# A change to a kernel

A Trainium2 kernel in raw Bass. Each change is traced through the code before it is run; then its result is given, and at the end why.

## The inputs

The reference program's inputs, by name, type and shape:

~~~text
x: float32 [8, 256, 512]
fside_S2_0: float32 [256]
ctx_2048: float32 [8, 256, 512]
L0_attn_w_qkv: float32 [1536, 512]
L0_attn_w_proj: float32 [512, 512]
L0_xattn_k: float32 [32, 512]
L0_ffn_gate: float32 [8, 512]
L0_ffn_expert_bias: float32 [8]
L0_ffn_w1: float32 [8, 256, 512]
L0_ffn_w2: float32 [8, 512, 256]
L0_ffn_w3: float32 [8, 256, 512]
L0_ffn_shared_w1: float32 [256, 512]
L0_ffn_shared_w2: float32 [512, 256]
L0_ffn_shared_w3: float32 [256, 512]
~~~

## The kernel

This version passes the check below. Parts that the changes do not touch are left out, as marked.

~~~python
from contextlib import ExitStack
import concourse.bass as bass
from concourse import mybir
from concourse.alu_op_type import AluOpType as ALU
F32 = mybir.dt.float32
F32R = mybir.dt.float32r
BF16 = mybir.dt.bfloat16
U32 = mybir.dt.uint32
I32 = mybir.dt.int32
ACT = mybir.ActivationFunctionType
AX = mybir.AxisListType
P = 128
B, N, D = 8, 256, 512
HEADS, DH = 16, 32
SCALE = float(DH) ** -0.5
MASKED = -9.0e15
FH, FI = 32, 8
E_N, HID = 8, 256
TOK = B * N
TILES = TOK // P
TB = N // P
C = D // P
HG, G = 4, 4
# ... lines 24 to 28 left out
GT = 4
KB = 1024
GROUPS = TILES // GT
TOP = 2
REGION = TOK // P
SLOTS = TOP * TILES + E_N - 1
REGIONS = E_N * REGION + E_N
ROW = D // 2 + 1
ZPAD = ROW
RING = 12
# ... lines 39 to 44 stand in the diff
    def begin(self, round_):
        self.base, self.k = round_ * self.per, 0
    def done(self, instruction):
        instruction.then_inc(self.sem, 1)
        self.k += 1
    def wait(self, apart=None):
        self.engine.wait_ge(self.sem, self.base + self.k)
        if apart is not None:
# ... lines 53 to 90 left out
def decoder_layer(nc, x, skip, ctx_t, wqkv_t, wproj_t, kpad, gate_t, ebias, w13_t, w2_t, sw13_t, sw2_t, out):
    stack = ExitStack()
    with stack:
# ... lines 94 to 99 left out
        x1 = at("x1", 32, [P, TILES, D], F32)
        x1T = at("x1T", 64, [P, C, TOK], F32)
        convT = at("convT", 96, [P, C, TOK], F32)
# ... lines 103 to 154 left out
        x2T = [at("x2T%d" % a, 8 * a, [P, C, GT * P], F32) for a in range(2)]
        x2Tl = [at("x2Tl%d" % a, 8 * a, [P, C, GT * P], F32R) for a in range(2)]
        x2Th = [at("x2Th%d" % a, 16 + 8 * a, [P, C, GT * P], F32R) for a in range(2)]
# ... lines 158 to 177 left out
        weight = part(GROUPS * TOP * GT)
# ... lines 179 to 198 left out
        dest = at("dest", 200.75, [P, GROUPS * GT * TOP], F32)
# ... lines 200 to 214 left out
        def bank(i):
            return ps[:, i, :]
# ... lines 217 to 240 left out
        kv_ready, kvh_ready, kvl_dve, kvl_pool, conv_ready, prod_ready, red_ready, filtered = (sem(n) for n in (
            "kv_ready", "kvh_ready", "kvl_dve", "kvl_pool", "conv_ready", "prod_ready", "red_ready", "filtered"))
        skstep, skprod_ready, wskip_ready, skip_ready = (sem(n) for n in (
            "skstep", "skprod_ready", "wskip_ready", "skip_ready"))
        w13_in, w2_in, sw_in, gate_in = (sem(n) for n in ("w13_in", "w2_in", "sw_in", "gate_in"))
        tables_made = sem("tables_made")
        cT_ready, cres_ready, cvar_ready, crstd_ready, cnmr_ready, x2_ready = (sem(n) for n in (
            "cT_ready", "cres_ready", "cvar_ready", "crstd_ready", "cnmr_ready", "x2_ready"))
        x2T_ready, x2T_copied, x2Th_copied, x2Tl_ready, sw13h_ready, sw13l_ready = (sem(n) for n in (
            "x2T_ready", "x2T_copied", "x2Th_copied", "x2Tl_ready", "sw13h_ready", "sw13l_ready"))
        logits_ready, gates_ready, chosen_ready, weight_ready, rank_ready, slots_ready = (sem(n) for n in (
            "logits_ready", "gates_ready", "chosen_ready", "weight_ready", "rank_ready", "slots_ready"))
        sh_a_ready, sh_sig, sh_silu, sh_b_ready, hs_ready = (sem(n) for n in (
            "sh_a_ready", "sh_sig", "sh_silu", "sh_b_ready", "hs_ready"))
        rows_ready, dest_ready, xs_zeroed, schedule_ready, y_row_ready = (sem(n) for n in (
            "rows_ready", "dest_ready", "xs_zeroed", "schedule_ready", "y_row_ready"))
        scattered = [sem("scattered%d" % a) for a in range(RING // TOP)]
# ... lines 258 to 261 left out
        sum_ready, y2_ready, yvar_ready, yrstd_ready, ynmr_ready, out_ready = (sem(n) for n in (
            "sum_ready", "y2_ready", "yvar_ready", "yrstd_ready", "ynmr_ready", "out_ready"))
        stored = [sem("stored%d" % a) for a in range(4)]
# ... lines 265 to 274 stand in the diff
            n %= RING
            return xrow_a[:, n, :] if n < 9 else xrow_b[:, n - 9, :]
        def early_bank(pos):
            return bank((0, 1, 2, LOGITS)[pos % 4])
        LOGITS, RANK = 6, 7
        EARLY = 6
        COUNTS = GROUPS * GT * E_N
        def xsT_bank(s):
            return bank_bf(s % 2)[:, 0:D]
        def up_bank(s):
            return bank(2 + s % 2)
        def hT_bank(s):
            return bank_bf(4 + s % 2 * 3)[:, 0:HID]
        def down_bank(s):
            return bank(5 + s % 2)
        def sum_bank(pos):
            return bank(pos % 4 if pos < EARLY else 4 + (pos - EARLY + 3) % 4)
# ... lines 292 to 320 left out
        CHUNK = 13
# ... lines 322 to 326 left out
        def _(sp):
            xv = x.rearrange("(t p) d -> p t d", p=P)
            sp.dma_start(x1[:, 0:TB, :], xv[:, 0:TB, :]).then_inc(x_first, 16)
# ... lines 330 to 333 left out
            sp.dma_start(x1[:, TB:TILES, :], xv[:, TB:TILES, :]).then_inc(x_rest, 16)
            sp.dma_start(ctxT[:, :, :], ctx_t.rearrange("(c p) t -> p c t", p=P)).then_inc(ctx_in, 16)
            sp.dma_start(skipb[:, :], bass.AP(skip.tensor, skip.offset, [[0, P], [1, FH * FI]])).then_inc(skip_in, 16)
# ... lines 337 to 341 left out
            row = D + P - 1
            sp.dma_start(toep_dram, bass.AP(k_dram.tensor, k_dram.offset + P - 1,
                                            [[row, 2 * FH], [-1, P], [1, D]])).then_inc(toep_made, 16)
# ... lines 345 to 357 left out
            rows = loaded(mybir.EngineType.SP, rowtab, 0, CHUNK, REGIONS - 1)
# ... lines 359 to 389 left out
        def _(pool):
# ... lines 391 to 405 left out
            def skip_term(j, w):
                for t in range(TB):
                    pool.wait_ge(w_free[w.side("x1T", t)], w.after("x1T", t))
                cols = ds(j * N, N)
# ... lines 410 to 445 left out
            def build_kv(h, s, reused):
# ... lines 447 to 449 left out
                for mc in (0, 2):
                    rows = slice(mc * B, (mc + 2) * B)
# ... lines 452 to 455 left out
            def low_part(h, s):
# ... lines 457 to 459 left out
                nc.gpsimd.tensor_tensor(kvl[:, s, mc, :], kv[:, s, mc, :], kvh[:, s, mc, :].bitcast(F32),
                                        ALU.subtract).then_inc(kvl_pool, 1)
            def add_filter(h, s):
# ... lines 463 to 466 left out
                nc.gpsimd.tensor_tensor(filter_cols(convT, h), filter_cols(convT, h), red[:, s, :, :],
                                        ALU.add).then_inc(conv_ready, 1)
# ... lines 469 to 473 left out
            def load_experts(dst, src, e0, e1, sem_):
                pool.dma_start(dst[:, e0:e1, :, :].rearrange("p e c o -> p (e c) o"),
                               src[e0:e1].rearrange("e (c p) o -> p (e c) o", p=P)).then_inc(sem_, 16)
# ... lines 477 to 489 left out
            for h in range(FH - 4, FH - 2):
                filter_step(h, h % 2, None, False)
            def lower_sw13(c):
                pool.wait_ge(sw13h_ready, c // 2 + 1)
                nc.gpsimd.tensor_tensor(sw13l[:, c:c + 2, :], sw13[:, c:c + 2, :], sw13h[:, c:c + 2, :].bitcast(F32),
                                        ALU.subtract).then_inc(sw13l_ready, 1)
            nc.gpsimd.tensor_copy(onesb[:, :], ones[:, :]).then_inc(tables_made, 1)
            nc.gpsimd.memset(earlier_ones[:, :], 1.0).then_inc(const_step, 1)
            nc.gpsimd.memset(lower8[:, :, :], 1.0).then_inc(const_step, 1)
            for table, step in ((iota8, 1), (iota_region, REGION * P), (iota_tile, P), (iota_slot, 1)):
                nc.gpsimd.iota(table[:, :], pattern=[[step, table.shape[1]]], base=0, channel_multiplier=0,
                               allow_small_or_imprecise_dtypes=True).then_inc(tables_made, 1)
            nc.gpsimd.iota(dest[:, :], pattern=[[TOP * P, TB], [TOP * N, B], [1, TOP]], base=1, channel_multiplier=TOP,
                           allow_small_or_imprecise_dtypes=True).then_inc(tables_made, 1)
            nc.gpsimd.iota(spare_row[:, :], pattern=[[P, SLOTS]], base=1 + TOP * TOK, channel_multiplier=1,
                           allow_small_or_imprecise_dtypes=True).then_inc(tables_made, 1)
            pool.wait_ge(const_step, 8)
            nc.gpsimd.affine_select(out=earlier_ones[:, :], in_=earlier_ones[:, :], compare_op=ALU.is_ge, fill=0.0,
                                    base=-1, pattern=[[1, P]], channel_multiplier=-1).then_inc(tables_made, 1)
            nc.gpsimd.affine_select(out=lower8[:, :, :], in_=lower8[:, :, :], compare_op=ALU.is_ge, fill=0.0,
                                    base=0, pattern=[[1, E_N], [-1, E_N]], channel_multiplier=0).then_inc(tables_made, 1)
            for h in range(FH - 3, FH - 1):
                add_filter(h, h % 2)
            lower_sw13(0)
            lower_sw13(2)
            def root2(g):
                pool.wait_ge(cvar_ready, g + 1)
# ... lines 517 to 527 stand in the diff
                    pool.wait_ge(slots_ready, g + 1)
                    pool.wait_ge(rows_ready, n + 1)
                    col = (g * TOP + k) * GT + i
                    nc.gpsimd.indirect_dma_start(
                        slot_dram.rearrange("r p d -> (r p) d"),
                        bass.IndirectOffsetOnAxis(ap=slots[:, col:col + 1], axis=0),
# ... lines 534 to 556 stand in the diff
                nc.gpsimd.indirect_dma_start(
                    y_dram, bass.IndirectOffsetOnAxis(ap=y_row[:, s % 8:s % 8 + 1], axis=0),
                    slot_y[:, s % 4, :].bitcast(F32), None).then_inc(ys_placed[s % 4], 16)
# ... lines 560 to 564 left out
            for pos in range(TILES):
                root3(pos)
        @block.scalar
        def _(act):
# ... lines 569 to 574 left out
            def round_weights(n):
                act.wait_ge(wrounded, n + 1)
                if n < 3:
                    cols = slice(n * D, (n + 1) * D)
                    nc.scalar.activation(wqkv[:, :, cols], wstage[:, :, cols], ACT.Copy,
                                         bias=-MAGIC).then_inc(wq_ready, 1)
                else:
                    nc.scalar.activation(wproj[:, :, :], pstage[:, :, :], ACT.Copy, bias=-MAGIC).then_inc(wq_ready, 1)
# ... lines 583 to 596 left out
            def pT_copy(b, w, h):
                side = w.side("pT", h)
                act.wait_ge(pT_ready, b * HEADS + h + 1)
                nc.scalar.activation(probsT[:, h % G, :], bank(WORK[side])[:, 0:3 * P],
                                     ACT.Copy).then_inc(w_free[side], 1)
            def front_copies(i, w):
                side = w.side("xqT", 0)
                act.wait_ge(xqT_ready, i + 1)
                nc.scalar.activation(xqT[:, :, :], bank_bf(WORK[side]).rearrange("p (c n) -> p c n", c=C),
                                     ACT.Copy).then_inc(w_free[side], 1)
                side = w.side("rs", 0)
                act.wait_ge(rs_ready, i + 1)
                nc.scalar.activation(rowscale[:, :], bank(WORK[side])[:, 0:N], ACT.Copy).then_inc(w_free[side], 1)
            def values(i, w):
                for t in range(TB):
                    side = w.side("v", t)
                    act.wait_ge(v_ready, i * TB + t + 1)
                    nc.scalar.activation(vS[:, t, :], bank(WORK[side]), ACT.Copy,
                                         scale=xinv[:, t:t + 1]).then_inc(w_free[side], 1)
            def attnT_copy(b, half_):
                act.wait_ge(pv_done, b * HEADS + (half_ + 1) * 2 * G)
                nc.scalar.activation(attnT[:, 2 * half_:2 * half_ + 2, :],
                                     bank(OUT).rearrange("p (g n) -> p g n", g=2),
                                     ACT.Copy).then_inc(attnT_copied, 1)
# ... lines 621 to 670 left out
            nc.scalar.activation(kfh[:, :], kf[:, :], ACT.Copy).then_inc(kh_ready, 1)
# ... lines 672 to 682 left out
            def upper_part(h, s):
                for mc in (slice(0, 2), slice(2, 3)):
                    act.wait_ge(kv_ready, h * 2 + mc.start // 2 + 1)
                    nc.scalar.activation(kvh[:, s, mc, :], kv[:, s, mc, :], ACT.Copy).then_inc(kvh_ready, 1)
# ... lines 687 to 689 left out
            nc.scalar.activation(x1[:, (B - 1) * TB:B * TB, :], xn[:, :, :], ACT.Copy).then_inc(x1_stored, 1)
            with act.Fori(1, FH // 2) as r:
                for s in range(2):
                    upper_part(r * 2 + s, s)
            act.wait_ge(sw_in, 32)
            for c in (0, 2):
                nc.scalar.activation(sw13h[:, c:c + 2, :], sw13[:, c:c + 2, :], ACT.Copy).then_inc(sw13h_ready, 1)
            def normalise2(g):
                act.wait_ge(cnmr_ready, g + 1)
                for i in range(GT):
                    row = x1[:, ORDER[g * GT + i], :]
                    nc.scalar.activation(row, row, ACT.Identity, bias=cnmr[g % 2][:, i:i + 1],
                                         scale=crstd[g % 2][:, i:i + 1]).then_inc(x2_ready, 1)
            def x2T_copy(g, i):
                pos = g * GT + i
                if pos == 0:
                    act.wait_ge(prod_ready, FH)
# ... lines 707 to 718 stand in the diff
                act.wait_ge(sh_a_ready, g * 2 + hc + 1)
                if g == 0 and hc == 0:
                    act.wait_ge(red_ready, FH)
# ... lines 722 to 755 stand in the diff
                    act.wait_ge(h_ready, s - 2)
                nc.scalar.activation(silu[:, s % 3, :], up_bank(s)[:, 0:HID], ACT.Silu).then_inc(silu_ready, 1)
            def y_copy(s):
# ... lines 759 to 761 left out
                nc.scalar.activation(slot_y[:, s % 4, :], down_bank(s), ACT.Copy).then_inc(y_ready, 1)
            def hT_copy(s):
# ... lines 764 to 766 left out
                nc.scalar.activation(hT[:, s % 3, :, :].rearrange("p c n -> p (c n)"), hT_bank(s),
                                     ACT.Copy).then_inc(hT_copied, 1)
# ... lines 769 to 775 left out
            def normalise3(pos):
# ... lines 777 to 779 left out
                nc.scalar.activation(orow[:, pos % 4, :], y2[:, pos % 4, :], ACT.Identity, bias=ynmr[pos % 4],
                                     scale=yrstd[pos % 4]).then_inc(out_ready, 1)
            for pos in range(TILES):
                normalise3(pos)
        @block.vector
        def _(dve):
# ... lines 786 to 796 left out
            def quantise_rows(src, sc, qf, q, st, ready):
# ... lines 798 to 802 left out
                nc.vector.tensor_scalar(q[:, :, :], qf[:, :, :], MAGIC, 127.0, ALU.subtract,
                                        ALU.min).then_inc(ready, 1)
# ... lines 805 to 983 left out
            def tile_normalise(t):
# ... lines 985 to 991 left out
                nc.vector.tensor_scalar(vare[:, t:t + 1], mv[:, 2 * t + 1:2 * t + 2], LN_EPS, None,
                                        ALU.add).then_inc(var_ready, 1)
                en.end()
            def tile_normalise_end(t):
                dve.wait_ge(rstd_ready, B + t)
                nc.vector.tensor_scalar(xn[:, t, :], resid[:, t, :], mv[:, 2 * t:2 * t + 1], rstd[:, t:t + 1],
                                        ALU.subtract, ALU.mult).then_inc(xn_ready, 1)
# ... lines 999 to 1002 left out
            def low_parts(h, s):
                dve.wait_ge(kvh_ready, h * 2 + 1)
                nc.vector.tensor_tensor(kvl[:, s, 0:2, :], kv[:, s, 0:2, :],
                                        kvh[:, s, 0:2, :].bitcast(F32), ALU.subtract).then_inc(kvl_dve, 1)
            def reduce_filter(h, s, more):
# ... lines 1008 to 1010 left out
                nc.vector.tensor_tensor(
                    prod[:, :].rearrange("p (n j i) -> p n j i", n=CB, i=FI),
                    ps[:, s * C:(s + 1) * C, :].rearrange("p c (b j i) -> p (c b) j i", b=B, i=FI),
                    over_i(filter_cols(ctxT, h)), ALU.mult).then_inc(prod_ready, 1)
                dve.wait_ge(prod_ready, h + 1)
                if not (isinstance(h, int) and h < 2):
                    dve.wait_ge(conv_ready, h - 1)
# ... lines 1018 to 1021 left out
            def last_skip_term(t):
                n = B - 1 + t + 1
                cols, per = slice((B - 1) * N + t * P, (B - 1) * N + (t + 1) * P), P // FI
                sums = wskip.rearrange("p (c h) -> p c h", c=C)[:, :, t * per:(t + 1) * per]
                dve.wait_ge(w_free[epilogue.side("x1T", t)], epilogue.after("x1T", t))
                nc.vector.tensor_tensor(convT[:, :, cols], x1T[:, :, cols], ctxT[:, :, cols], ALU.mult).then_inc(skstep, 1)
                dve.wait_ge(skstep, n)
                nc.vector.tensor_tensor(convT[:, :, cols], convT[:, :, cols],
# ... lines 1030 to 1033 left out
                nc.vector.reduce_sum(sums, convT[:, :, cols].rearrange("p c (h i) -> p c h i", i=FI),
                                     axis=AX.X).then_inc(wskip_ready, 1)
                dve.wait_ge(wskip_ready, n)
                nc.vector.tensor_tensor(convT[:, :, cols].rearrange("p c (h i) -> p c h i", i=FI),
                                        ctxT[:, :, cols].rearrange("p c (h i) -> p c h i", i=FI),
# ... lines 1039 to 1047 left out
            with dve.Fori(1, FH // 2 - 1) as r:
                for s in range(2):
                    reduce_filter(r * 2 + s, s, True)
            reduce_filter(FH - 2, (FH - 2) % 2, False)
            dve.wait_ge(gate_in, 32)
            dve.wait_ge(tables_made, 9)
            fr = Count(dve, front_step)
            def residual2(g, i):
# ... lines 1056 to 1062 stand in the diff
                fr.wait()
                for i in range(GT):
                    fr.done(nc.vector.bn_aggr(cmv[g % 2][:, 2 * i:2 * i + 2], cstats[g % 2][:, 6 * i:6 * i + 6]))
                fr.wait()
                nc.vector.tensor_scalar(cvare[g % 2], cmv[g % 2].rearrange("p (t k) -> p t k", k=2)[:, :, 1], LN_EPS, None,
                                        ALU.add).then_inc(cvar_ready, 1)
            def shift2(g):
                dve.wait_ge(crstd_ready, g + 1)
                nc.vector.scalar_tensor_tensor(cnmr[g % 2], cmv[g % 2].rearrange("p (t k) -> p t k", k=2)[:, :, 0], -1.0,
                                               crstd[g % 2], ALU.mult, ALU.mult).then_inc(cnmr_ready, 1)
            def by_expert(a, n):
                return a.rearrange("p (n e) -> p n e", n=n)
            def choose(g):
                dve.wait_ge(gates_ready, g + 1)
                fr.done(nc.vector.tensor_tensor(by_expert(biased, GT), by_expert(scores[g % 2], GT),
                                                biasb[:, :].unsqueeze(1).to_broadcast([P, GT, E_N]), ALU.add))
                fr.wait()
                for i in range(GT):
                    cols = slice(i * E_N, (i + 1) * E_N)
                    fr.done(nc.vector.max(top8[:, cols], biased[:, cols]))
                fr.wait()
                for i in range(GT):
                    cols = slice(i * E_N, (i + 1) * E_N)
                    fr.done(nc.vector.max_index(idx8[:, cols], top8[:, cols], biased[:, cols]))
                fr.wait()
                fr.done(nc.vector.tensor_copy(idxf.rearrange("p (k i) -> p k i", k=TOP),
                                              idx8[:, :].rearrange("p (i k) -> p k i", i=GT)[:, 0:TOP, :]))
                fr.wait()
                fr.done(nc.vector.tensor_tensor(by_expert(onehot, TOP * GT),
                                                iota8[:, :].unsqueeze(1).to_broadcast([P, TOP * GT, E_N]),
                                                idxf.unsqueeze(2).to_broadcast([P, TOP * GT, E_N]), ALU.is_equal))
                fr.wait()
                fr.done(nc.vector.tensor_tensor(chosen[:, g, :], onehot[:, 0:GT * E_N], onehot[:, GT * E_N:], ALU.add))
                fr.done(nc.vector.tensor_tensor(picked.rearrange("p (k n) -> p k n", k=TOP),
                                                onehot.rearrange("p (k n) -> p k n", k=TOP),
                                                scores[g % 2].unsqueeze(1).to_broadcast([P, TOP, GT * E_N]), ALU.mult))
                fr.wait()
                with nc.allow_low_precision("counts up to 4, exact in bf16"):
                    nc.vector.reduce_sum(chosen_sum[:, g, :], chosen[:, g, :].rearrange("p (i e) -> p e i", i=GT),
                                         axis=AX.X).then_inc(chosen_ready, 1)
                nc.vector.reduce_sum(weight[:, g * TOP * GT:(g + 1) * TOP * GT], by_expert(picked, TOP * GT),
                                     axis=AX.X).then_inc(weight_ready, 1)
            def place(g):
                dve.wait_ge(weight_ready, g + 1)
                dve.wait_ge(rank_ready, g + 1)
                cols = slice(g * GT * E_N, (g + 1) * GT * E_N)
                fr.done(nc.vector.tensor_tensor(by_expert(slot8, GT), by_expert(bank(RANK)[:, cols], GT),
                                                iota_region[:, :].unsqueeze(1).to_broadcast([P, GT, E_N]), ALU.add))
                fr.wait()
                fr.done(nc.vector.tensor_tensor(picked.rearrange("p (k n) -> p k n", k=TOP),
                                                onehot.rearrange("p (k n) -> p k n", k=TOP),
                                                slot8.unsqueeze(1).to_broadcast([P, TOP, GT * E_N]), ALU.mult))
                fr.wait()
                fr.done(nc.vector.reduce_sum(slotf, by_expert(picked, TOP * GT), axis=AX.X))
                fr.wait()
                nc.vector.tensor_copy(slots[:, g * TOP * GT:(g + 1) * TOP * GT], slotf).then_inc(slots_ready, 1)
            def shared_hidden(g, hc):
                n = g * 2 + hc + 1
                dve.wait_ge(sh_sig, n)
                nc.vector.tensor_tensor(sig[:, hc, :], sig[:, hc, :], shared_bank(g, hc, 0), ALU.mult).then_inc(sh_silu, 1)
                dve.wait_ge(sh_silu, n)
                dve.wait_ge(sh_b_ready, n)
                nc.vector.tensor_tensor(hsT[:, hc, g * GT * P:(g + 1) * GT * P], sig[:, hc, :], shared_bank(g, hc, 1),
                                        ALU.mult).then_inc(hs_ready, 1)
            def schedule():
                counts = bank(RANK)[:, COUNTS:COUNTS + E_N]
                fr.done(nc.vector.tensor_tensor(by_expert(over, E_N), counts.unsqueeze(2).to_broadcast([P, E_N, REGION]),
                                                iota_tile[:, :].unsqueeze(1).to_broadcast([P, E_N, REGION]), ALU.is_gt))
                fr.wait()
                fr.done(nc.vector.reduce_sum(n_tiles, by_expert(over, E_N), axis=AX.X))
                fr.wait()
                fr.done(nc.vector.tensor_tensor(by_expert(upto, E_N), lower8[:, :, :],
                                                n_tiles.unsqueeze(1).to_broadcast([P, E_N, E_N]), ALU.mult))
                fr.wait()
                fr.done(nc.vector.reduce_sum(n_upto, by_expert(upto, E_N), axis=AX.X))
                fr.wait()
                fr.done(nc.vector.tensor_tensor(by_expert(done8, SLOTS), n_upto.unsqueeze(1).to_broadcast([P, SLOTS, E_N]),
                                                iota_slot[:, :].unsqueeze(2).to_broadcast([P, SLOTS, E_N]), ALU.is_le))
                fr.wait()
                fr.done(nc.vector.reduce_sum(expert, by_expert(done8, SLOTS), axis=AX.X))
                fr.done(nc.vector.tensor_tensor(by_expert(done_n, SLOTS), by_expert(done8, SLOTS),
                                                n_tiles.unsqueeze(1).to_broadcast([P, SLOTS, E_N]), ALU.mult))
                fr.wait()
                nc.vector.tensor_scalar(exptab[:, 0:SLOTS], expert, E_N - 1.0, None, ALU.min).then_inc(schedule_ready, 1)
                fr.done(nc.vector.reduce_sum(gone, by_expert(done_n, SLOTS), axis=AX.X))
                fr.wait()
                fr.done(nc.vector.tensor_tensor(within, iota_slot[:, :], gone, ALU.subtract))
                fr.wait()
                nc.vector.scalar_tensor_tensor(rowtab[:, 0:SLOTS], expert, float(REGION), within, ALU.mult,
                                               ALU.add).then_inc(schedule_ready, 1)
            for i in range(GT):
                residual2(0, i)
# ... lines 1155 to 1178 stand in the diff
                nc.vector.tensor_tensor(row, early_bank(pos), row, ALU.add).then_inc(early_added, 1)
            def xsT_copy(s):
                dve.wait_ge(xsT_ready, s + 1)
# ... lines 1182 to 1191 left out
            def y_rows(s):
# ... lines 1193 to 1198 left out
                nc.vector.tensor_tensor(y_row[:, s % 8:s % 8 + 1], spare[:, s % 8:s % 8 + 1], mark,
                                        ALU.add).then_inc(y_row_ready, 1)
# ... lines 1201 to 1206 left out
            def residual3(pos):
# ... lines 1208 to 1210 left out
                nc.vector.tensor_tensor(y2[:, pos % 4, :], sum_bank(pos), x1[:, ORDER[pos], :],
                                        ALU.add).then_inc(y2_ready, 1)
# ... lines 1213 to 1217 left out
                nc.vector.tensor_scalar(yvare[pos % 4], ymv[pos % 4][:, 1:2], LN_EPS, None, ALU.add).then_inc(yvar_ready, 1)
# ... lines 1219 to 1228 left out
        def _(pe):
# ... lines 1230 to 1271 left out
            def score(b, p, w):
# ... lines 1273 to 1280 left out
                for t in (1, 0):
                    lo, hi = (0, P) if t == 0 else (P, 3 * P)
                    for g in range(k0, k1):
                        rows = slice(g * DH, (g + 1) * DH)
# ... lines 1285 to 1299 left out
            def weigh(p, w):
# ... lines 1301 to 1303 left out
                for k in range(3):
                    for h in hs:
                        g, cols = h % G, slice(h * DH, (h + 1) * DH)
# ... lines 1307 to 1394 left out
            with pe.Fori(1, B - 1) as b:
# ... lines 1396 to 1400 left out
                transpose_oq(B - 1, t, epilogue)
                project(t, epilogue)
# ... lines 1403 to 1409 stand in the diff
                    if hh % 2 == 0:
                        pe.wait_ge(toep_in[q], r * 32 + 32)
                    if hh >= 2 or not first:
                        pe.wait_ge(prod_ready, h - 1)
                    for lc in range(C):
                        if lc == 0:
                            pe.wait_ge(kvl_dve, h + 1)
                        if lc == 2:
# ... lines 1418 to 1423 stand in the diff
                                last = nc.tensor.matmul(bank(s * C + lc), toep[:, q, hh % 2, part, block_],
                                                        moving[:, s, mc, :], start=mc == 0 and n == 0,
                                                        stop=mc == lc and n == 2)
                    last = nc.tensor.matmul(bank(s * C + C - 1), diag_t[:, q, hh % 2, :], kv[:, s, C - 1, :],
# ... lines 1428 to 1455 stand in the diff
                if g > 0:
                    pe.wait_ge(gates_ready, g)
                for i in range(GT):
                    pe.wait_ge(x2T_copied, g * GT + i + 1)
                    for c in range(C):
# ... lines 1461 to 1483 stand in the diff
                        last.then_inc(ready, 1)
            def rank(g):
                pe.wait_ge(chosen_ready, g + 1)
                n = GT * E_N
                out = bank(RANK)[:, g * n:(g + 1) * n]
                nc.tensor.matmul(out, earlier_ones[:, :], chosen[:, g, :], start=True, stop=False)
                for j in range(GT - 1):
                    last = nc.tensor.matmul(out[:, (j + 1) * E_N:].rearrange("p (i e) -> p i e", e=E_N), onesb[:, :],
                                     chosen[:, g, j * E_N:(j + 1) * E_N].unsqueeze(1).to_broadcast(
                                         [P, GT - 1 - j, E_N]), start=False, stop=g == 0 and j == GT - 2)
                for j in range(g):
                    last = nc.tensor.matmul(out.rearrange("p (i e) -> p i e", e=E_N), onesb[:, :],
                                     chosen_sum[:, j, :].unsqueeze(1).to_broadcast([P, GT, E_N]), start=False,
                                     stop=j == g - 1)
                if g == GROUPS - 1:
                    for j in range(GROUPS):
# ... lines 1500 to 1538 stand in the diff
                    pe.wait_ge(early_added, pos - 3)
                for hc in range(2):
                    last = nc.tensor.matmul(early_bank(pos), hsT[:, hc, pos * P:(pos + 1) * P], sw2[:, hc, :],
                                            start=hc == 0, stop=hc == 1)
# ... lines 1543 to 1647 left out
~~~

## The check

Each version is built for the chip and then run in the instruction-level simulator with its race detector on. The run must end, and the outputs must be finite and agree with the reference within bounds. A version can fail by a data race, a semaphore race, a deadlock, NaN or inf, wrong values, a read of memory that it has not written, or a refusal by the build. The simulator fills memory that was never written with NaN and refuses most reads of bytes that still belong to an earlier tile. The race detector takes semaphore waits and drains, with what follows from them, as order. Queue order serves between TensorE's matmuls and transposes, except in the row-tile case below; on another engine it does not order a compute instruction's write after an earlier compute instruction's read, whatever the distance. It also counts as data races, when nothing orders them, two engines on one PSUM bank and 32-partition quadrant, reads included; two matmuls from different row tiles of one tiling mode into one bank and quadrant; and two Pool instructions in which different Q7 cores both read or both write the same 16 partitions, the cores being counted from each operand's start partition. A wait on an engine's compute instruction covers its earlier compute instructions. Most reads of SBUF or PSUM bytes last written under another tensor's name are refused, padding included.

## Change 1, to the kernel above

~~~diff
--- before.py
+++ after.py
@@ -39,6 +39,14 @@
 ORDER = [b * TB + half for half in range(TB) for b in range(B)]
 def ds(i, n):
     return bass.ds(i, n)
+def tiles_of(kind, g, *places):
+    return [(kind, g * GT + i) for i in places]
+FRONT_USES = tiles_of("conv", 0, 0, 1, 2)
+FRONT_USES += tiles_of("x2", 0, 0, 1) + tiles_of("conv", 1, 0) + tiles_of("x2", 0, 2, 3) + tiles_of("conv", 1, 1)
+FRONT_USES += tiles_of("conv", 1, 2, 3) + tiles_of("x2", 1, 0, 1) + tiles_of("conv", 2, 0)
+FRONT_USES += tiles_of("x2", 1, 2, 3) + tiles_of("conv", 2, 1, 2, 3)
+FRONT_USES += tiles_of("conv", 3, 0, 1, 2) + tiles_of("x2", 2, 0, 1) + tiles_of("conv", 3, 3) + tiles_of("x2", 2, 2, 3)
+FRONT_USES += tiles_of("x2", 3, 0, 1, 2, 3)
 class Steps:
     def __init__(self, engine, sem, per):
         self.engine, self.sem, self.per = engine, sem, per
@@ -265,10 +273,10 @@
         early_ready, early_added = sem("early_ready"), sem("early_added")
         front_step, dve_waited, pool_waited = sem("front_step"), sem("dve_waited"), sem("pool_waited")
         W13_EARLY = 4
-        def front_use(pos, second):
-            return pos // GT * 2 * GT + (GT if second else 0) + pos % GT
-        def front_bank(pos, second):
-            return bank(front_use(pos, second) % 3)
+        def front_bank(kind, pos):
+            if (kind, pos) == ("conv", GT - 1):
+                return bank(3)
+            return bank(FRONT_USES.index((kind, pos)) % 3)
         def shared_bank(g, hc, w):
             return bank(3 + (4 * g + 2 * hc + w) % 3)
         def xrow(n):
@@ -517,11 +525,12 @@
                 nc.gpsimd.tensor_tensor(crstd[g % 2], cvare[g % 2], half.to_broadcast([P, GT]),
                                         ALU.pow).then_inc(crstd_ready, 1)
             def lower_x2T(g):
-                pool.wait_ge(logits_ready, g + 1)
                 pool.wait_ge(x2Th_copied, g * GT + GT)
-                for c in range(C):
-                    nc.gpsimd.tensor_tensor(x2Tl[g % 2][:, c, :], x2T[g % 2][:, c, :],
-                                            x2Th[g % 2][:, c, :].bitcast(F32), ALU.subtract).then_inc(x2Tl_ready, 1)
+                for half_ in range(2):
+                    pool.wait_ge(logits_ready, 2 * g + half_ + 1)
+                    cols = slice(half_ * 2 * P, (half_ + 1) * 2 * P)
+                    nc.gpsimd.tensor_tensor(x2Tl[g % 2][:, :, cols], x2T[g % 2][:, :, cols],
+                                            x2Th[g % 2][:, :, cols].bitcast(F32), ALU.subtract).then_inc(x2Tl_ready, 1)
             def scatter(g, i):
                 for k in range(TOP):
                     n = (g * GT + i) * TOP + k
@@ -534,23 +543,32 @@
                         xrow(n).bitcast(F32), None).then_inc(scattered[n // TOP % (RING // TOP)], 16)
             root2(0)
             add_filter(FH - 1, 1)
+            lower_x2T(0)
+            root2(1)
             pool.wait_ge(filtered, FH)
             pool.wait_ge(prod_ready, FH)
             load_experts(w13, w13_t, W13_EARLY, E_N, w13_in)
             load_experts(w2, w2_t, 0, E_N, w2_in)
             pool.wait_ge(xs_zeroed, 16)
-            for g in range(GROUPS):
-                lower_x2T(g)
-                if g > 0:
-                    scatter(g - 1, 0)
-                    scatter(g - 1, 1)
-                if g + 1 < GROUPS:
-                    root2(g + 1)
-                if g > 0:
-                    scatter(g - 1, 2)
-                    scatter(g - 1, 3)
+            scatter(0, 0)
+            scatter(0, 1)
+            lower_x2T(1)
+            root2(2)
+            scatter(0, 2)
+            scatter(0, 3)
+            scatter(1, 0)
+            root2(3)
+            scatter(1, 1)
+            lower_x2T(2)
+            scatter(1, 2)
+            scatter(1, 3)
+            scatter(2, 0)
+            scatter(2, 1)
+            lower_x2T(3)
+            scatter(2, 2)
+            scatter(2, 3)
             for i in range(GT):
-                scatter(GROUPS - 1, i)
+                scatter(3, i)
             def place_slots(s):
                 pool.wait_ge(y_row_ready, s + 1)
                 pool.wait_ge(y_ready, s + 1)
@@ -707,12 +725,12 @@
                 if g >= 2 and i == 0:
                     act.wait_ge(sh_b_ready, 2 * (g - 1))
                 act.wait_ge(x2T_ready, pos + 1)
-                src = front_bank(pos, True).rearrange("p (c n) -> p c n", c=C)
+                src = front_bank("x2", pos).rearrange("p (c n) -> p c n", c=C)
                 cols = slice(i * P, (i + 1) * P)
                 nc.scalar.activation(x2T[g % 2][:, :, cols], src, ACT.Copy).then_inc(x2T_copied, 1)
                 nc.scalar.activation(x2Th[g % 2][:, :, cols], src, ACT.Copy).then_inc(x2Th_copied, 1)
             def gates(g):
-                act.wait_ge(logits_ready, g + 1)
+                act.wait_ge(logits_ready, 2 * g + 2)
                 cols = slice(g * GT * E_N, (g + 1) * GT * E_N)
                 nc.scalar.activation(scores[g % 2], bank(LOGITS)[:, cols], ACT.Sigmoid).then_inc(gates_ready, 1)
             def shared_sigmoid(g, hc):
@@ -722,34 +740,55 @@
                 if g >= 1:
                     act.wait_ge(hs_ready, (g - 1) * 2 + hc + 1)
                 nc.scalar.activation(sig[:, hc, :], shared_bank(g, hc, 0), ACT.Sigmoid).then_inc(sh_sig, 1)
-            def rows(g):
+            def rows(g, i):
                 act.wait_ge(weight_ready, g + 1)
-                for i in range(GT):
-                    for k in range(TOP):
-                        n = (g * GT + i) * TOP + k
-                        if n >= RING:
-                            act.wait_ge(scattered[n // TOP % (RING // TOP)], 16 * TOP * (n // RING))
-                        col = (g * TOP + k) * GT + i
-                        nc.scalar.activation(xrow(n)[:, D:].bitcast(F32), dest[:, n:n + 1], ACT.Copy).then_inc(dest_ready, 1)
-                        nc.scalar.activation(xrow(n)[:, 0:D], x1[:, ORDER[g * GT + i], :], ACT.Copy,
-                                             scale=weight[:, col:col + 1]).then_inc(rows_ready, 1)
+                for k in range(TOP):
+                    n = (g * GT + i) * TOP + k
+                    if n >= RING:
+                        act.wait_ge(scattered[n // TOP % (RING // TOP)], 16 * TOP * (n // RING))
+                    col = (g * TOP + k) * GT + i
+                    nc.scalar.activation(xrow(n)[:, D:].bitcast(F32), dest[:, n:n + 1], ACT.Copy).then_inc(dest_ready, 1)
+                    nc.scalar.activation(xrow(n)[:, 0:D], x1[:, ORDER[g * GT + i], :], ACT.Copy,
+                                         scale=weight[:, col:col + 1]).then_inc(rows_ready, 1)
             normalise2(0)
             for i in range(GT):
                 x2T_copy(0, i)
-            for g in range(GROUPS):
-                gates(g)
+            gates(0)
+            shared_sigmoid(0, 0)
+            normalise2(1)
+            x2T_copy(1, 0)
+            x2T_copy(1, 1)
+            rows(0, 0)
+            x2T_copy(1, 2)
+            x2T_copy(1, 3)
+            rows(0, 1)
+            gates(1)
+            rows(0, 2)
+            shared_sigmoid(0, 1)
+            rows(0, 3)
+            normalise2(2)
+            for g in range(1, GROUPS):
+                more = g + 1 < GROUPS
+                if not more:
+                    rows(g, 0)
+                    rows(g, 1)
                 shared_sigmoid(g, 0)
-                if g + 1 < GROUPS:
-                    normalise2(g + 1)
+                if more:
                     x2T_copy(g + 1, 0)
                     x2T_copy(g + 1, 1)
-                else:
-                    rows(g)
-                shared_sigmoid(g, 1)
-                if g + 1 < GROUPS:
+                    rows(g, 0)
                     x2T_copy(g + 1, 2)
                     x2T_copy(g + 1, 3)
-                    rows(g)
+                    rows(g, 1)
+                    gates(g + 1)
+                rows(g, 2)
+                if not more:
+                    rows(g, 3)
+                shared_sigmoid(g, 1)
+                if more:
+                    rows(g, 3)
+                if g + 2 < GROUPS:
+                    normalise2(g + 2)
             def slot_silu(s):
                 act.wait_ge(up_ready, s + 1)
                 if s >= 3:
@@ -1056,7 +1095,7 @@
                 pos = g * GT + i
                 row = x1[:, ORDER[pos], :]
                 dve.wait_ge(cT_ready, pos + 1)
-                nc.vector.tensor_tensor(row, front_bank(pos, False), row, ALU.add).then_inc(cres_ready, 1)
+                nc.vector.tensor_tensor(row, front_bank("conv", pos), row, ALU.add).then_inc(cres_ready, 1)
                 dve.wait_ge(cres_ready, pos + 1)
                 fr.done(nc.vector.bn_stats(cstats[g % 2][:, 6 * i:6 * i + 6], row))
             def moments2(g):
@@ -1155,24 +1194,41 @@
             moments2(0)
             reduce_filter(FH - 1, (FH - 1) % 2, False)
             shift2(0)
-            for g in range(GROUPS):
-                if g + 1 < GROUPS:
-                    residual2(g + 1, 0)
-                    residual2(g + 1, 1)
-                    shared_hidden(g, 0)
-                    residual2(g + 1, 2)
-                    residual2(g + 1, 3)
-                    moments2(g + 1)
-                    choose(g)
-                    shift2(g + 1)
-                    shared_hidden(g, 1)
-                    place(g)
-                else:
-                    choose(g)
-                    shared_hidden(g, 0)
-                    place(g)
-                    schedule()
-                    shared_hidden(g, 1)
+            residual2(1, 0)
+            residual2(1, 1)
+            choose(0)
+            residual2(1, 2)
+            residual2(1, 3)
+            moments2(1)
+            place(0)
+            shift2(1)
+            shared_hidden(0, 0)
+            residual2(2, 0)
+            residual2(2, 1)
+            residual2(2, 2)
+            choose(1)
+            residual2(2, 3)
+            moments2(2)
+            shared_hidden(0, 1)
+            residual2(3, 0)
+            shift2(2)
+            residual2(3, 1)
+            place(1)
+            residual2(3, 2)
+            shared_hidden(1, 0)
+            residual2(3, 3)
+            moments2(3)
+            shift2(3)
+            choose(2)
+            shared_hidden(1, 1)
+            place(2)
+            shared_hidden(2, 0)
+            choose(3)
+            shared_hidden(2, 1)
+            place(3)
+            schedule()
+            shared_hidden(3, 0)
+            shared_hidden(3, 1)
             for pos in range(EARLY):
                 dve.wait_ge(early_ready, pos + 1)
                 row = x1[:, ORDER[pos], :]
@@ -1403,7 +1459,7 @@
             for t in range(TB):
                 pe.wait_ge(xn_ready, B + t)
                 transpose_x1(B - 1, t, epilogue)
-            def filters(r, first):
+            def filters(r, first, between=None):
                 for hh in range(4):
                     h = r * 4 + hh
                     s, q = hh % 2, hh // 2
@@ -1418,6 +1474,8 @@
                             pe.wait_ge(kvl_pool, h + 1)
                         if lc == C - 1:
                             pe.wait_ge(kv_ready, h * 2 + 2)
+                            if between is not None and hh == 3:
+                                between()
                         for mc in range(min(lc + 1, C - 1)):
                             block_ = slice((lc - mc) * P, (lc - mc + 1) * P)
                             for n, (part, moving) in enumerate(((0, kvh), (1, kvh), (0, kvl))):
@@ -1428,28 +1486,29 @@
                                             start=False, stop=True)
                     last.then_inc(filtered, 1)
             filters(0, True)
-            with pe.Fori(1, FH // 4) as r:
+            with pe.Fori(1, FH // 4 - 1) as r:
                 filters(r, False)
             pe.wait_ge(gate_in, 32)
             pe.wait_ge(sw_in, 32)
             pe.wait_ge(tables_made, 9)
-            def front_free(pos, second):
-                use = front_use(pos, second) - 3
+            def front_free(kind, pos):
+                use = FRONT_USES.index((kind, pos)) - 3
                 if use >= 0:
-                    was = use // (2 * GT) * GT + use % GT
-                    pe.wait_ge(x2Th_copied if use % (2 * GT) >= GT else cres_ready, was + 1)
+                    was, n = FRONT_USES[use]
+                    pe.wait_ge(x2Th_copied if was == "x2" else cres_ready, n + 1)
             def transpose_conv(pos):
-                front_free(pos, False)
+                if pos != GT - 1:
+                    front_free("conv", pos)
                 for c in range(C):
                     t = ORDER[pos]
-                    last = nc.tensor.transpose(front_bank(pos, False)[:, c * P:(c + 1) * P], convT[:, c, t * P:(t + 1) * P],
+                    last = nc.tensor.transpose(front_bank("conv", pos)[:, c * P:(c + 1) * P], convT[:, c, t * P:(t + 1) * P],
                                                ident[:, :])
                 last.then_inc(cT_ready, 1)
             def transpose_x2(pos):
                 pe.wait_ge(x2_ready, pos + 1)
-                front_free(pos, True)
+                front_free("x2", pos)
                 for c in range(C):
-                    last = nc.tensor.transpose(front_bank(pos, True)[:, c * P:(c + 1) * P],
+                    last = nc.tensor.transpose(front_bank("x2", pos)[:, c * P:(c + 1) * P],
                                                x1[:, ORDER[pos], c * P:(c + 1) * P], ident[:, :])
                 last.then_inc(x2T_ready, 1)
             def gate_logits(g):
@@ -1461,23 +1520,27 @@
                         col = (g * GT + i) * E_N
                         last = nc.tensor.matmul(bank(LOGITS)[:, col:col + E_N], x2T[g % 2][:, c, i * P:(i + 1) * P],
                                                 gate[:, c, :], start=c == 0, stop=c == C - 1)
-                last.then_inc(logits_ready, 1)
-            def shared_up(g, hc, terms):
-                for w, ready in ((0, sh_a_ready), (1, sh_b_ready)):
+                    if i % 2:
+                        last.then_inc(logits_ready, 1)
+            def shared_up(g, hc, terms, parts=(0, 1)):
+                for w in parts:
+                    ready = (sh_a_ready, sh_b_ready)[w]
                     cols = slice(w * HID + hc * P, w * HID + (hc + 1) * P)
                     for n in terms:
                         if n == 0 and w == 0:
                             pe.wait_ge(x2Th_copied, g * GT + GT)
                         if n == 0:
                             use = 4 * g + 2 * hc + w - 3
+                            if use == -3:
+                                pe.wait_ge(cres_ready, GT)
                             if use >= 0:
                                 pe.wait_ge(hs_ready if use % 2 else sh_silu, use // 2 + 1)
                         if n == 1 and g == 0 and hc == 0 and w == 0:
                             pe.wait_ge(sw13l_ready, 2)
                         weights, moving = ((sw13h, x2Th), (sw13l, x2Th), (sw13h, x2Tl))[n]
                         for c in range(C):
-                            if n == 2 and w == 0 and hc == 0:
-                                pe.wait_ge(x2Tl_ready, g * C + c + 1)
+                            if n == 2 and w == 0 and hc == 0 and c == 0:
+                                pe.wait_ge(x2Tl_ready, 2 * g + 2)
                             last = nc.tensor.matmul(shared_bank(g, hc, w), weights[:, c, cols], moving[g % 2][:, c, :],
                                                     start=n == 0 and c == 0, stop=n == 2 and c == C - 1)
                     if 2 in terms:
@@ -1500,39 +1563,62 @@
                         last = nc.tensor.matmul(bank(RANK)[:, COUNTS:COUNTS + E_N], onesb[:, :], chosen_sum[:, j, :],
                                                 start=j == 0, stop=j == GROUPS - 1)
                 last.then_inc(rank_ready, 1)
-            pe.wait_ge(prod_ready, FH - 1)
-            pe.wait_ge(conv_ready, FH // 2)
-            for i in range(GT):
-                transpose_conv(i)
-            for i in range(GT):
-                transpose_x2(i)
+            def first_tiles():
+                pe.wait_ge(prod_ready, FH - 1)
+                pe.wait_ge(conv_ready, FH // 2)
+                for i in range(GT):
+                    transpose_conv(i)
+            filters(FH // 4 - 1, False, first_tiles)
+            transpose_x2(0)
+            transpose_x2(1)
+            transpose_conv(GT)
+            transpose_x2(2)
+            transpose_x2(3)
+            transpose_conv(GT + 1)
             pe.wait_ge(prod_ready, FH)
             gate_logits(0)
             pe.wait_ge(sw13h_ready, 2)
-            for g in range(GROUPS):
-                more = g + 1 < GROUPS
+            shared_up(0, 0, (0, 1))
+            transpose_conv(GT + 2)
+            transpose_conv(GT + 3)
+            rank(0)
+            shared_up(0, 0, (2,))
+            shared_up(0, 1, (0, 1), (0,))
+            transpose_x2(GT)
+            transpose_x2(GT + 1)
+            pe.wait_ge(conv_ready, FH)
+            transpose_conv(2 * GT)
+            shared_up(0, 1, (0, 1), (1,))
+            transpose_x2(GT + 2)
+            transpose_x2(GT + 3)
+            transpose_conv(2 * GT + 1)
+            gate_logits(1)
+            transpose_conv(2 * GT + 2)
+            shared_up(0, 1, (2,))
+            transpose_conv(2 * GT + 3)
+            for g in range(1, GROUPS):
+                conv, x2 = (g + 2) * GT, (g + 1) * GT
+                if conv < TILES:
+                    transpose_conv(conv)
+                    transpose_conv(conv + 1)
                 shared_up(g, 0, (0, 1))
-                if more:
-                    if g == 1:
-                        pe.wait_ge(conv_ready, FH)
-                    transpose_conv((g + 1) * GT)
-                    transpose_conv((g + 1) * GT + 1)
+                rank(g)
+                if conv < TILES:
+                    transpose_conv(conv + 2)
                 shared_up(g, 0, (2,))
-                if more:
-                    transpose_conv((g + 1) * GT + 2)
-                    transpose_conv((g + 1) * GT + 3)
-                    shared_up(g, 1, (0, 1))
-                    transpose_x2((g + 1) * GT)
-                    transpose_x2((g + 1) * GT + 1)
-                    shared_up(g, 1, (2,))
-                    transpose_x2((g + 1) * GT + 2)
-                    transpose_x2((g + 1) * GT + 3)
-                    rank(g)
+                if x2 < TILES:
+                    transpose_x2(x2)
+                    transpose_x2(x2 + 1)
+                shared_up(g, 1, (0, 1), (0,))
+                if conv < TILES:
+                    transpose_conv(conv + 3)
+                if x2 < TILES:
+                    transpose_x2(x2 + 2)
+                    transpose_x2(x2 + 3)
+                shared_up(g, 1, (0, 1), (1,))
+                if x2 < TILES:
                     gate_logits(g + 1)
-                else:
-                    rank(g)
-                    shared_up(g, 1, (0, 1))
-                    shared_up(g, 1, (2,))
+                shared_up(g, 1, (2,))
             pe.wait_ge(gates_ready, GROUPS)
             for pos in range(EARLY):
                 if pos >= 4:
~~~

### Trace

1. Hunks in order.
   - FRONT_USES: list of tile uses of PSUM banks 0–2.
   - `front_bank(kind, pos)`: indexes that list, with conv 3 put in bank 3.
   - `lower_x2T`: split in column halves, two `x2Tl_ready` increments per group instead of four, waits on `logits_ready` 2g+1 and 2g+2.
   - Pool tail: unrolled, `lower_x2T(0)` and `root2(1)` moved ahead of the expert loads.
   - Scalar: `gates` waits 2g+2, `rows(g, i)` per tile, new order.
   - DVE: bank names, new order of residual2, choose, place, shared_hidden.
   - PE: `filters` takes `between`; the `Fori` ends at FH // 4 - 1 = 7; `filters(7, False, first_tiles)` is moved below the waits on `gate_in`, `sw_in`, `tables_made`.
   - PE: `front_free`, `gate_logits` (increment per two tiles), `shared_up` with `parts`, and a new main order.

2. FRONT_USES by hand: 0–2 are conv 0,1,2; 3 x2 0; 4 x2 1; 5 conv 4; 6 x2 2; 7 x2 3; 8 conv 5; 9 conv 6; 10 conv 7; 11 x2 4; 12 x2 5; 13 conv 8; 14 x2 6; 15 x2 7; 16–18 conv 9,10,11; 19–21 conv 12,13,14; 22 x2 8; 23 x2 9; 24 conv 15; 25, 26 x2 10, 11; 27–30 x2 12–15. PE issue order: conv 0–3 in `first_tiles`, x2 0,1, conv 4, x2 2,3, conv 5, then conv 6,7, x2 4,5, conv 8, x2 6,7, conv 9,10,11; trip g=1 gives conv 12,13,14, x2 8,9, conv 15, x2 10,11; g=2 gives x2 12–15. The two agree, so waiting for use minus 3 names the true previous tenant.

3. Is bank 3 safe for conv 3? It last held h=30 (s=0, banks 0–3), read by `reduce_filter(30)`; `pe.wait_ge(prod_ready, FH - 1)` is 31, which covers it. The next tenant is `shared_bank(0,0,0)` = bank 3, with use = -3 and `pe.wait_ge(cres_ready, GT)`. That closes bank 3.

4. Does `between` break an accumulation? It runs at hh=3, lc=3, before the first matmul of bank 1*4+3 = 7. Transposes go to banks 0–3, and the groups of banks 4–6 are already complete. No `first_mm` clears an open group there, since the Trainium skill's PSUM page confines a clear to one bank.

5. Semaphore totals. `logits_ready` rises at i=1 and i=3, two per group; `gates` waits 2g+2 and `lower_x2T` 2g+1, 2g+2. `x2Tl_ready` is two per group and PE waits 2g+2 at the first term-2 matmul with w=0, hc=0. The counts match.

6. The moved block: what does PE now wait for before h=28..31? After `with pe.Fori(1, FH // 4 - 1) as r: filters(r, False)` PE has done r=0..6, which is h=0..27. The next PE lines are `pe.wait_ge(gate_in, 32)`, `pe.wait_ge(sw_in, 32)`, `pe.wait_ge(tables_made, 9)`. Only later comes `filters(FH // 4 - 1, False, first_tiles)` with r=7, h=28..31. Before the change r=7 was inside the loop, ahead of these waits.

7. Who raises `tables_made` to 9? On Pool: the `onesb` copy 1, four iotas 5, `dest` 6, `spare_row` 7, two `affine_select` 9. The printed lines give exactly nine. All stand after `for h in range(FH - 4, FH - 2): filter_step(h, h % 2, None, False)`, that is h=28 and 29.

8. Can Pool get through that loop while PE has finished only h=27? The body of `filter_step` is left out, but the printed tail fixes its content. After the tables come `for h in range(FH - 3, FH - 1): add_filter(h, h % 2)`, adding 29 and 30, and later `add_filter(FH - 1, 1)`, adding 31. Nothing printed afterwards adds filter 28. `conv_ready` rises one per filter, and `reduce_filter(h)` waits `conv_ready, h - 1` so that slot h%2 of `red` is free, which requires the adds through h-2. For h=30 that is 29 increments, filters 0..28. DVE runs `reduce_filter(FH - 2)` before its own `tables_made` wait. So filter 28 is added on Pool before the table block, inside `filter_step`.

9. What does `add_filter(28)` need? It reads `red[:, s, :, :]`, the reduction of filter 28's product, counted by `red_ready`. DVE makes that from `ps[:, s * C:(s + 1) * C, :]`, the banks PE fills for h=28 and announces with `last.then_inc(filtered, 1)` reaching 29. That matmul set is in `filters(7)`, still behind PE's `tables_made` wait. The exact wait lines of `add_filter` are left out; without one, filter 28 would be added from a slot not yet written, which the passing version cannot do.

10. The cycle: PE at `tables_made` ≥ 9 → Pool's table block → `add_filter(28)` → `red_ready` 29 → `reduce_filter(28)` on DVE → `filtered` 29 → PE's `filters(7)`. Could another engine raise `tables_made`? The nine printed increments exactly fill the target, and the last two are `affine_select` on Pool, so no. Could Pool's later instructions pass a blocked one? Each engine has one instruction stream and the Trainium skill's PSUM page calls the GpSimd queue strict FIFO, so the table block stays behind the blocked add.

11. Remaining places. `lower_x2T(0)` now precedes `pool.wait_ge(prod_ready, FH)`; the logits it waits for are issued after PE's own `pe.wait_ge(prod_ready, FH)`. `transpose_conv(2 * GT)` keeps `pe.wait_ge(conv_ready, FH)`, and `add_filter(31)` precedes `lower_x2T(0)` on Pool, so that part has no loop. `root2(1)` needs `moments2(1)`, residuals 4–7, whose transposes do not depend on the expert loads. These never come into play if step 10 holds.

12. Weighing: bank rotation and counts agree. The fault is ordering: the `tables_made` wait was left ahead of the last filter quartet, while Pool makes the tables only after adding a filter of that quartet. It occurs on every schedule. The forecast is a hang with PE, Pool and DVE waiting on one another.

Verdict before the run: it deadlocks (chance of passing: 4 in 100).

### Result

The version deadlocked.

~~~text
DeadlockException: Deadlock detected!
simulate(): machine quiescent with 6 timeline(s) still parked — deadlock:
  Core 0: PE waits for SP, SP waits for PL, PL waits for PE.
  The program has branches, so an instruction said to be still to come may never run.
  Core 0: PE is stuck at I-5399 (EventSemaphore, just before kernel.py:1482): gate_in (Sem172) is 0 and must be >= 32. SP I-161 (DMACopy, kernel.py:363) would add 16, but comes 2 instructions after I-159, where SP is stuck; 1 more instruction would add to it.
  Core 0: SP is stuck at I-159 (DMACopy, kernel.py:361): kv_ready (Sem157) is 60 and must be >= 64. PL I-1180 (TensorTensor, kernel.py:460) would add 1, but comes 1 instruction after I-1179, where PL is stuck; 3 more instructions would add to it.
  Core 0: PL is stuck at I-1179 (EventSemaphore, just before kernel.py:460): filtered (Sem164) is 28 and must be >= 29. PE I-5431 (Matmult, kernel.py:1485) would add 1, but comes 30 instructions after I-5399, where PE is stuck; 3 more instructions would add to it.
  Core 0: DVE is stuck at I-8841 (FusedRegOps, just before kernel.py:1050): filtered (Sem164) is 28 and must be >= 29. PE I-5431 (Matmult, kernel.py:1485) would add 1, but comes 30 instructions after I-5399, where PE is stuck; 3 more instructions would add to it.
  Core 0: ACT is stuck at I-2061 (Activation, kernel.py:704): kv_ready (Sem157) is 60 and must be >= 61. PL I-1180 (TensorTensor, kernel.py:460) would add 1, but comes 1 instruction after I-1179, where PL is stuck; 3 more instructions would add to it.
~~~

## Trying a fix

Steps 6 and 12 found the misplaced quartet. PE stops at the block's first wait, gate_in (0 of 32), before tables_made; SP waits for kv_ready 64, at 60; PL's kv write waits for filtered 29, at 28. A repair must issue filters 28 to 31 before those waits.

~~~diff
--- before.py
+++ after.py
@@ -1489,7 +1489,4 @@
             with pe.Fori(1, FH // 4 - 1) as r:
                 filters(r, False)
-            pe.wait_ge(gate_in, 32)
-            pe.wait_ge(sw_in, 32)
-            pe.wait_ge(tables_made, 9)
             def front_free(kind, pos):
                 use = FRONT_USES.index((kind, pos)) - 3
@@ -1570,4 +1567,7 @@
                     transpose_conv(i)
             filters(FH // 4 - 1, False, first_tiles)
+            pe.wait_ge(gate_in, 32)
+            pe.wait_ge(sw_in, 32)
+            pe.wait_ge(tables_made, 9)
             transpose_x2(0)
             transpose_x2(1)
~~~

PE can raise filtered to 29 and beyond, so PL finishes its kv writes and SP reaches the gate load. The first four conv transposes use neither gate, shared weights nor tables, and their prod_ready wait of 31 needs only filters already issued. All three waits still precede gate_logits(0). The remaining risk is a race or cycle in the new order of tiles, which the early hang hid; the printed waits appear to close there. Chance of passing: 85 in 100.

The patched version passed the check.

The run confirms that, with the quartet ahead of the three waits, the version ends without a hang or a reported race; the patched version was not run on a chip. The patch cures the fault and keeps the whole reordering. It adds no other order, though `transpose_x2(0)` up to `transpose_conv(GT + 1)` still stand behind waits whose data `gate_logits(0)` and later lines read first. The "must" in the repair is stricter than the messages support: they name only `filtered` at 29 as the next count Pool needs, so they do not show that all of filters 28 to 31 had to precede the waits.

## Why change 1 failed

The deciding rule is that each engine runs its own stream in order, so PE cannot reach a filter that stands behind a blocked wait. Before the change the `Fori` ran up to `FH // 4`, so every quartet came ahead of the three waits.

A chip would be expected to hang too: the Trainium skill's page on debugging hangs lists an unsatisfiable set of semaphore waits as a usual cause (not run).

The trace in hindsight. The forecast was right. Step 6 decided it: the waits stood before the quartet with h=28..31.

Step 10 starts "PE at `tables_made` ≥ 9"; PE stopped earlier, at `gate_in`. Step 12 says "PE, Pool and DVE waiting on one another"; the reported cycle is PE, SP, Pool, with DVE parked on `filtered`. Step 6 quoted `gate_in`, but steps 7 to 10 followed only `tables_made`.

The `tables_made` link would likely close a cycle too, but it was not reached. Steps 8 and 9 inferred the left-out `filter_step` and `add_filter` bodies; Pool was in fact held while raising `kv_ready`. The patched version settles the bank rotation and counts for the simulator.

To carry over. When work that other engines wait for is moved behind waits on its own engine, trace each wait it now follows back through every engine to see whether the awaited increment needs the moved work.
